# A change to a kernel

A Trainium2 kernel in raw Bass. Each change is traced through the code before it is run; then its result is given, and at the end why.

## The inputs

From the reference program:

~~~python
kernel_name = 'mk_decoder_preln_d1_seqx_r4_61b5e3'
~~~

The reference program's inputs, by name, type and shape:

~~~text
x: float32 [16, 256, 256]
ctx_1024: float32 [16, 256, 256]
L0_attn_Wk: float32 [256, 256]
L0_attn_bk: float32 [256]
L0_attn_Wv: float32 [256, 256]
L0_attn_bv: float32 [256]
L0_attn_Wq: float32 [256, 256]
L0_attn_bq: float32 [256]
L0_xattn_Wq: float32 [256, 1024]
L0_xattn_bq: float32 [1024]
L0_xattn_Wk: float32 [256, 1024]
L0_xattn_bk: float32 [1024]
L0_xattn_Wv: float32 [256, 1024]
L0_xattn_bv: float32 [1024]
L0_xattn_Wo: float32 [1024, 256]
L0_xattn_bo: float32 [256]
L0_ffn_W_up: float32 [64, 1024]
L0_ffn_A_up: float32 [64, 64, 32]
L0_ffn_B_up: float32 [64, 64, 32]
L0_ffn_scale_up: float32 [1]
L0_ffn_bias_up: float32 [4096]
L0_ffn_W_down: float32 [64, 4096]
L0_ffn_A_down: float32 [64, 32, 64]
L0_ffn_B_down: float32 [64, 32, 64]
L0_ffn_scale_down: float32 [1]
L0_ffn_bias_down: float32 [1024]
~~~

## The kernel

This version passes the check below. Parts that the changes do not touch are left out, as marked.

~~~python
import math
from contextlib import ExitStack
import numpy as np
import concourse.bass as bass
from concourse import mybir
F32 = mybir.dt.float32
I32 = mybir.dt.int32
U32 = mybir.dt.uint32
ALU = mybir.AluOpType
ACT = mybir.ActivationFunctionType
P = 128
BATCH, SEQ, DIM = 16, 256, 256
RT = SEQ // P
CT = DIM // P
HEADS, KEY = 16, 64
PAIRS = HEADS // 2
EXPERTS, TOPK = 64, 2
TOKENS = SEQ * DIM // 1024
D1, F1 = 32, 64
UP_TOK = P // D1
UP_GROUPS = TOKENS // UP_TOK
DN_TOK = 8
DN_GROUPS = TOKENS // DN_TOK
UP_SLOTS, DN_SLOTS = 4, 3
GROUPS = UP_GROUPS + DN_GROUPS
CHOOSERS = {"pool": {"up": range(0, 2), "dn": range(0, 0)},
            "dve": {"up": range(2, 5), "dn": range(0, 8)},
            "act": {"up": range(5, 8), "dn": range(8, 16)}}
LOADED = 4
CHOOSE_PARTS = 2
LN_EPS = 1e-5
BIG = 1.0e9
TOP = 3.0e38
def at(b, per_batch, k):
    return b * per_batch + k
def hold(eng, passed, sem, value):
    eng.wait_ge(sem, value)
    eng.sem_inc(passed, 1)
def spread(ap, axis, n):
    wide = ap.unsqueeze(axis)
    shape = list(wide.shape)
    shape[axis] = n
    return wide.to_broadcast(shape)
def decoder_layer(nc, t, out):
    ctx = ExitStack()
    with ctx:
        def sb(name, shape, dt=F32):
            return ctx.enter_context(nc.sbuf_tensor(name, shape, dt))
        def sem(name):
            return ctx.enter_context(nc.semaphore(name))
# ... lines 51 to 74 left out
        x = sb("x", [P, RT, DIM])
        x1 = sb("x1", [P, RT, DIM])
        x2 = sb("x2", [P, RT, DIM])
        ctxT = sb("ctxT", [P, CT, SEQ])
# ... lines 79 to 92 left out
        pair = [shared[:, 4, i * 256:(i + 1) * 256].rearrange("p (t d) -> p t d", t=RT) for i in (0, 1)]
        fpower = sb("fpower", [P, RT])
        fnorm = sb("fnorm", [P, RT])
        fscale = sb("fscale", [P, RT])
# ... lines 97 to 103 left out
        pre = [pre_both[i * F1:(i + 1) * F1, :] for i in (0, 1)]
        own = sb("own", [P, TOKENS * D1])
        A_UP, B_UP = TOPK * UP_TOK * F1, TOPK * F1
        A_DN, B_DN = DN_TOK * TOPK * D1, DN_TOK // 2 * TOPK * D1
        chosen_up = [sb(f"chosen_up{i}", [P, A_UP + B_UP]) for i in range(UP_SLOTS)]
        chosen_dn = [sb(f"chosen_dn{i}", [P, A_DN + B_DN]) for i in range(DN_SLOTS)]
        yT = sb("yT", [P, CT, SEQ])
        W = [sb(f"W{i}", [P, A_DN // 2]) for i in (0, 1)]
        top_val = sb("top_val", [F1, 8])
        top_idx = sb("top_idx", [F1, 8], U32)
        gap = sb("gap", [F1, 1])
        egap = sb("egap", [F1, 1])
        den = sb("den", [F1, 1])
        prob = sb("prob", [F1, TOPK])
        place = sb("place", [F1, TOPK])
        route_diag = sb("route_diag", [F1, 2 * TOKENS * TOPK])
        pm = sb("pm", [P, TOKENS])
        offsets = sb("offsets", [1, TOKENS * TOPK], I32)
        wnat = h[:, 0:1536].rearrange("p (i j c) -> p i j c", i=3, j=2)
        dft = h[:, 1536:2048].rearrange("p (j f) -> p j f", j=2)
        bv_wide = h[:, 2048:3072].rearrange("p (m n) -> p m n", m=PAIRS)
        bnat = h[:, 3072:3078].rearrange("p (j i) -> p j i", j=2)
        bo_row = h[0:1, 3328:3584]
        def bank(name):
            return ctx.enter_context(nc.psum_tensor(name, [P, 512], F32))
        TR, S0, S1, PT, O, FA, FB, G = (bank(n) for n in ("TR", "S0", "S1", "PT", "O", "FA", "FB", "G"))
        S, F, X = [S0, S1], [FA, FB], [O, TR]
        k_banks = v_banks = [S0, S1, PT, O]
        q_banks = [PT, O, FA, FB]
        fourier_tables, key_tables, attn_tables, ffn_tables = (
            sem("fourier_tables"), sem("key_tables"), sem("attn_tables"), sem("ffn_tables"))
        folded, folded_kept, bv_spread, bias_made, vals_ones, exponents = (
            sem("folded"), sem("folded_kept"), sem("bv_spread"), sem("bias_made"), sem("vals_ones"), sem("exponents"))
        x_loaded, ctx_loaded, out_stored = sem("x_loaded"), sem("ctx_loaded"), sem("out_stored")
        ln_stats = [sem(f"ln{i}_stats") for i in (1, 2, 3)]
        ln_moments = [sem(f"ln{i}_moments") for i in (1, 2, 3)]
        ln_rstd = [sem(f"ln{i}_rstd") for i in (1, 2, 3)]
        ln_done = [sem(f"ln{i}_done") for i in (1, 2, 3)]
        xn_turned, xnT_ready = sem("xn_turned"), sem("xnT_ready")
        proj_done = sem("proj_done")
        proj_kept = sem("proj_kept")
        straight, crossed, lane_fixed = sem("straight"), sem("crossed"), sem("lane_fixed")
        summed, Q_ready, Qsq_ready = sem("summed"), sem("Q_ready"), sem("Qsq_ready")
        inverse_done, fpower_kept = sem("inverse_done"), sem("fpower_kept")
        fnorm_step, fscale_ready = sem("fnorm_step"), sem("fscale_ready")
        x1_done, x1_biased, x2_done = sem("x1_done"), sem("x1_biased"), sem("x2_done")
# ... lines 150 to 155 left out
        chosen_act, chosen_dve, chosen_pool = sem("chosen_act"), sem("chosen_dve"), sem("chosen_pool")
        zeroed, x2_biased = sem("zeroed"), sem("x2_biased")
        logits_done, top_found, gap_exp = sem("logits_done"), sem("top_found"), sem("gap_exp")
        gap_ready, route_step, route_ready = sem("gap_ready"), sem("route_step"), sem("route_ready")
        route_spread, pm_ready, offsets_ready = sem("route_spread"), sem("pm_ready"), sem("offsets_ready")
        first_done, W_ready, second_done = sem("first_done"), sem("W_ready"), sem("second_done")
        hidden_in, h_ready, y_kept = sem("hidden_in"), sem("h_ready"), sem("y_kept")
        y_turned, out_ready = sem("y_turned"), sem("out_ready")
        result_free = sem("result_free")
        passed = sem("passed")
        FOURIER_LOADS = 6
        KEY_LOADS = 6
        ATTN_LOADS = 4
        FFN_LOADS = 9
        block = ctx.enter_context(nc.Block())
        def own_parts(n, il):
            dst = own[n * D1:(n + 1) * D1, :].rearrange("j (g n r c i) -> j n i c g r", n=UP_TOK, r=4, c=CT, i=4)
            src = xn3T[il * D1:(il + 1) * D1, :, :].rearrange("j c (g n r) -> j n c g r", n=UP_TOK, r=4)
            return dst[:, n, il], src[:, n]
        def share_of(name, layer):
            units = CHOOSERS[name][layer]
            return units, units.start * (UP_GROUPS if layer == "up" else DN_GROUPS)
        def fetch_offsets(held, kind, n, name):
            layer, g, step = ("up", n, 2 * F1) if n < UP_GROUPS else ("dn", n - UP_GROUPS, 2 * D1)
            if g % LOADED:
                return
            units, first = share_of(name, layer)
            first += g * len(units)
            values = nc.values_load_multi_w_load_instructions(
                offsets[0:1, first:first + LOADED * len(units)], engines=[kind], min_val=0, max_val=(EXPERTS - 1) * step,
                skip_runtime_bounds_check_because="an index of one of 64 logits times the table's step")[1]
            for i, value in enumerate(values):
                later, unit = divmod(i, len(units))
                held[later, units[unit]] = value
        def choose_up(copy, held, g, units):
            to = chosen_up[g % UP_SLOTS]
            for unit in units:
                n, k = divmod(unit, TOPK)
                a, b = (k * UP_TOK + n) * F1, A_UP + k * F1
                dst = to[n * D1:(n + 1) * D1, a:a + F1]
                dst = bass.AP(dst.tensor, dst.offset, [dst.ap[0], [b - a, 2], [1, F1]])
                src = experts_up[:, bass.ds(held[g % LOADED, unit], 2 * F1)]
                last = copy(dst, src.rearrange("p (m c) -> p m c", m=2))
            return last
        def choose_dn(copy, held, g, units):
            to = chosen_dn[g % DN_SLOTS]
            for unit in units:
                n, k = divmod(unit, TOPK)
                u, half = n // 2, n % 2
                a, b = ((u * TOPK + k) * 2 + half) * D1, A_DN + (u * TOPK + k) * D1
                dst = to[half * F1:(half + 1) * F1, a:a + D1]
                dst = bass.AP(dst.tensor, dst.offset, [dst.ap[0], [b - a, 2], [1, D1]])
                src = experts_dn[:, bass.ds(held[g % LOADED, unit], 2 * D1)]
                last = copy(dst, src.rearrange("p (m c) -> p m c", m=2))
            return last
        def both_halves(run, eng):
            run(0, None)
            with eng.Fori(0, BATCH - 1) as c:
                run(c + 1, c)
            run(None, BATCH - 1)
        ORDER = [("ln3_stats", None), ("ln1_stats", None), ("ln3", None), ("ln1", None),
                 ("k_proj", 0), ("k_proj", 1), ("k_proj", 2), ("ln3_turn", None), ("ln1_turn", None), ("k_proj", 3),
                 ("logits_up", None), ("route_top_up", None), ("f_proj", None),
                 ("product_kv", None), ("route_up", None), ("choose", (0, 0)), ("cumulate", None), ("v_proj", 0),
                 ("choose", (1, 0)), ("product_q", None), ("v_proj", 1), ("choose", (2, 0))]
        beside_up = {0: [("v_proj", 2)], 1: [("v_proj", 3), ("Q", None)], 3: [("inverse", None)], 5: [("power", None)],
                     6: [("fpower", None)], 7: [("x1", 0)], 8: [("x1", 1)],
                     9: [("ln2_stats", 0)], 10: [("ln2_stats", 1)], 12: [("ln2", 0)], 13: [("ln2", 1), ("ln2_turn", None)],
                     15: [("q_proj", 0)], 16: [("q_proj", 1)]}
        for g in range(UP_GROUPS + 1):
            ORDER.append(("up", g))
            if g + 3 < UP_GROUPS:
                ORDER.append(("choose", (g + 3, 0)))
            ORDER += beside_up.get(g, [])
        ORDER += [("logits_dn", None), ("route_top_dn", None)]
        for i in range(HEADS + 4):
            ORDER.append(("head", i))
            if i == 0:
                ORDER += [("q_proj", 2), ("route_dn", None)]
            if i == 1:
                ORDER.append(("q_proj", 3))
            if 2 <= i < 2 + 2 * DN_GROUPS:
                ORDER.append(("choose", (UP_GROUPS + (i - 2) // 2, i % 2)))
            if i >= 5:
                ORDER.append(("dn_second" if i % 2 == 0 else "dn_first", (i - 5) // 2))
        ORDER += [("wo", 0), ("dn_second", DN_GROUPS - 1), ("wo", 1), ("final", None), ("wo_add", None)]
        FFN_STEPS = {"ln3_stats", "ln3", "ln3_turn", "x2_bias", "logits_up", "route_top_up", "route_up", "choose", "up",
                     "logits_dn", "route_top_dn", "route_dn", "dn_first", "dn_second", "final"}
        def go(steps, b, c):
            for name, n in ORDER:
                which = c if name in FFN_STEPS else b
                if which is None or name not in steps:
                    continue
                if n is None:
                    steps[name](which)
                else:
                    steps[name](which, n)
        @block.sync
# ... lines 254 to 258 left out
            def load(b):
                if not isinstance(b, int) or b > 0:
                    sp.wait_ge(x1_done, at(b, 2, 0))
                    sp.wait_ge(proj_done, at(b, 15, -4))
                sp.dma_start(x[:, :, :], t["x"][b].rearrange("(t p) c -> p t c", p=P)).then_inc(x_loaded, 16)
                sp.dma_start(ctxT[:, :, :], t["ctxT"][b].rearrange("(t p) s -> p t s", p=P)).then_inc(ctx_loaded, 16)
            def store(c):
                sp.wait_ge(out_ready, at(c, 1, 1))
                sp.dma_start(out[c].rearrange("(t p) c -> p t c", p=P), xn3[:, :, :]).then_inc(out_stored, 16)
                sp.wait_ge(out_stored, at(c, 16, 16))
                sp.sem_inc(result_free, 1)
# ... lines 270 to 295 left out
        def _(pool):
# ... lines 297 to 303 left out
            def deviation(b, k):
                hold(pool, passed, ln_moments[k], at(b, 2, 2))
                pool.tensor_scalar(var_eps[:, k, :], moments[:, k, :, 1], LN_EPS, None, ALU.add).then_inc(ln_rstd[k], 1)
                pool.wait_ge(ln_rstd[k], at(b, 2, 1))
                pool.tensor_tensor(rstd[:, k, :], var_eps[:, k, :], inv_root[:, :], ALU.pow).then_inc(ln_rstd[k], 1)
            def fpower_root(b):
                pool.wait_ge(fpower_kept, at(b, 1, 1))
                pool.tensor_tensor(fnorm[:, :], fpower[:, :], root[:, :], ALU.pow).then_inc(fnorm_step, 1)
                hold(pool, passed, fnorm_step, at(b, 2, 1))
                pool.tensor_scalar(fnorm[:, :], fnorm[:, :], 1e-9, None, ALU.add).then_inc(fnorm_step, 1)
            def cross(b, k, left, left_sem, left_n, right):
                pool.wait_ge(left_sem, left_n)
                pool.wait_ge(proj_kept, at(b, 26, 12 + 2 * k))
                pool.tensor_tensor(prodB[:, 0:256], left[:, 0:256], right[:, 256:512], ALU.mult).then_inc(crossed, 1)
                pool.tensor_tensor(prodB[:, 256:512], left[:, 256:512], right[:, 0:256], ALU.mult).then_inc(crossed, 1)
                pool.wait_ge(straight, at(b, 2, k + 1))
                hold(pool, passed, crossed, at(b, 4, 2 * k + 2))
                to, zero = (0, 256) if k == 0 else (256, 0)
                pool.tensor_copy(prodB[0:1, to:to + 256], prodA[0:1, 256:512]).then_inc(lane_fixed, 1)
                pool.memset(prodB[0:1, zero:zero + 256], 0.0).then_inc(lane_fixed, 1)
                hold(pool, passed, lane_fixed, at(b, 6, 3 * k + 2))
                pool.memset(prodA[0:1, 256:512], 0.0).then_inc(lane_fixed, 1)
            def bias_x1(b):
                pool.wait_ge(ln_done[1], at(b, 2, 2))
                pool.wait_ge(bias_made, 1)
                pool.tensor_tensor(x1[:, :, :], x1[:, :, :], spread(out_bias[:, :], 1, RT), ALU.add).then_inc(x1_biased, 1)
            def bias_x2(c):
                pool.wait_ge(ffn_tables, 16 * FFN_LOADS)
                pool.wait_ge(ln_done[2], at(c, 2, 2))
                pool.tensor_tensor(x2[:, :, :], x2[:, :, :], spread(bias_dn[:, :], 1, RT), ALU.add).then_inc(x2_biased, 1)
            held = {}
            def choose(c, n_part):
                n = n_part[0]
                if n < UP_GROUPS:
                    fetch_offsets(held, mybir.EngineType.Pool, n, "pool")
                    if n >= UP_SLOTS:
                        hold(pool, passed, second_done, at(c, GROUPS, n - UP_SLOTS + 1))
                    choose_up(pool.tensor_copy, held, n, CHOOSERS["pool"]["up"]).then_inc(chosen_pool, 1)
            def route_up(c):
                hold(pool, passed, offsets_ready, at(c, 2, 1))
# ... lines 344 to 350 left out
        def _(act):
# ... lines 352 to 361 left out
            def k_proj(b, r):
                act.wait_ge(proj_done, at(b, 15, r + 1))
                for i in range(2):
                    m = 2 * r + i
                    act.activation(kT[:, m, :], k_banks[r][:, i * 256:(i + 1) * 256], ACT.Identity,
                                   bias=bk[:, m:m + 1]).then_inc(proj_kept, 1)
            def keep_xnT(b, k):
                act.wait_ge(xn_turned, at(b, 2, k))
                act.copy(xnT[:, :, :], TR[:, :].rearrange("p (c s) -> p c s", c=CT)).then_inc(xnT_ready, 1)
            def f_proj(b):
                for i, (dst, s) in enumerate(((kF, S0), (vF, S1), (qF, PT))):
                    act.wait_ge(proj_done, at(b, 15, 5 + i))
                    for half in range(2):
                        act.activation(dst[:, half * 256:(half + 1) * 256], s[:, half * 256:(half + 1) * 256],
                                       ACT.Identity, bias=bf[:, half, i:i + 1]).then_inc(proj_kept, 1)
            def v_proj(b, r):
                if isinstance(b, int) and r == 0:
                    act.wait_ge(vals_ones, 2)
                act.wait_ge(proj_done, at(b, 15, 8 + r))
                act.copy(vals[:, r // 2, (r % 2) * 8:(r % 2) * 8 + 8, 0:KEY],
                         v_banks[r][:, :].rearrange("p (h d) -> p h d", d=KEY)).then_inc(proj_kept, 1)
            def inverse(b):
                act.wait_ge(Q_ready, at(b, 2, 2))
                act.activation(Qsq, Q, ACT.Square).then_inc(Qsq_ready, 1)
            def q_proj(b, r):
                act.wait_ge(proj_done, at(b, 15, 12 + r))
                for i in range(2):
                    m = 2 * r + i
                    act.activation(qT[:, m, :], q_banks[r][:, i * 256:(i + 1) * 256], ACT.Identity,
                                   bias=bq_neg[:, m:m + 1], scale=-1.0 / math.sqrt(KEY)).then_inc(proj_kept, 1)
            def head(b, i):
                e = i - 2
# ... lines 394 to 405 left out
            def ln3(c):
                act.wait_ge(xn3_turned, at(c, 1, 1))
                act.copy(xn3T[:, :, :], FA[:, :].rearrange("p (c s) -> p c s", c=CT)).then_inc(xn3T_ready, 1)
            def spread_tokens(c):
                act.wait_ge(xn3T_ready, at(c, 1, 1))
                act.wait_ge(zeroed, 1 + UP_SLOTS + DN_SLOTS)
                for n in (0, 1):
                    for il in range(4):
                        act.copy(*own_parts(n, il)).then_inc(own_act, 1)
            def route_exp(c, layer):
                act.wait_ge(gap_ready, at(c, 2, layer + 1))
                act.activation(egap[:, :], gap[:, :], ACT.Exp).then_inc(gap_exp, 1)
            def route(c, layer):
                hold(act, passed, offsets_ready, at(c, 2, layer + 1))
            held = {}
            def choose(c, n_part):
                n, part = n_part
                layer = "up" if n < UP_GROUPS else "dn"
                units = CHOOSERS["act"][layer]
                if part == 0:
                    fetch_offsets(held, mybir.EngineType.Activation, n, "act")
                if n < UP_GROUPS:
                    choose_up(act.copy, held, n, units).then_inc(chosen_act, 1)
                else:
                    g = n - UP_GROUPS
                    if g >= DN_SLOTS and part == 0:
                        hold(act, passed, second_done, at(c, GROUPS, n - DN_SLOTS + 1))
                    cut = len(units) // CHOOSE_PARTS
                    last = choose_dn(act.copy, held, g, units[:cut] if part == 0 else units[cut:])
                    if part == CHOOSE_PARTS - 1:
                        last.then_inc(chosen_act, 1)
            def up(c, g):
                if g == 0:
                    return
                g -= 1
                act.wait_ge(hidden_in, at(c, 16, g + 1))
                cols = slice(g * UP_TOK * F1, (g + 1) * UP_TOK * F1)
                act.activation(h[0:F1, cols], pre[g % 2], ACT.Gelu).then_inc(h_ready, 1)
                above = h[F1:P, cols].rearrange("p (u c) -> p u c", c=2 * F1)[:, :, 0:2 * F1 - F1 // 2]
                shifted = pre[g % 2].rearrange("p (u c) -> p u c", c=2 * F1)[:, :, F1 // 2:2 * F1]
                act.activation(above, shifted, ACT.Gelu).then_inc(h_ready, 1)
            steps = {"k_proj": k_proj, "ln1_turn": lambda b: keep_xnT(b, 1), "f_proj": f_proj, "v_proj": v_proj,
                     "inverse": inverse, "ln2_turn": lambda b: keep_xnT(b, 2), "q_proj": q_proj, "head": head,
                     "ln3_turn": ln3, "logits_up": spread_tokens, "route_top_up": lambda c: route_exp(c, 0), "route_up": lambda c: route(c, 0),
                     "up": up, "route_top_dn": lambda c: route_exp(c, 1), "route_dn": lambda c: route(c, 1),
                     "choose": choose}
            both_halves(lambda b, c: go(steps, b, c), act)
        @block.tensor
        def _(pe):
            pe.wait_ge(fourier_tables, 16 * FOURIER_LOADS)
            for i, s in enumerate((S0, S1, PT)):
                for ct in range(CT):
                    for j in range(2):
# ... lines 459 to 488 left out
            def turn(b, k):
                pe.wait_ge(ln_done[k - 1], at(b, 2, 2))
                if k == 1:
                    pe.wait_ge(pair_kept, at(b, 8, 0))
                else:
                    pe.wait_ge(x1_done, at(b, 2, 2))
                for ct in range(CT):
                    for rt in range(RT):
                        mm = pe.transpose(TR[:, ct * 256 + rt * P:ct * 256 + (rt + 1) * P],
                                          xn[:, rt, ct * P:(ct + 1) * P], ident[:, :])
                mm.then_inc(xn_turned, 1)
            def f_proj(b):
                pe.wait_ge(xnT_ready, at(b, 2, 1))
                for i, s in enumerate((S0, S1, PT)):
                    pe.wait_ge(proj_kept, at(b, 26, 2 * i + 2))
                    for half in range(2):
                        for ct in range(CT):
                            mm = pe.matmul(s[:, half * 256:(half + 1) * 256], wf[:, ct, i, half * P:(half + 1) * P],
                                           xnT[:, ct, :], start=(ct == 0), stop=(ct == CT - 1))
                    mm.then_inc(proj_done, 1)
            def v_proj(b, r):
                if r == 0:
                    pe.wait_ge(attn_tables, 16 * ATTN_LOADS)
                pe.wait_ge(proj_kept, at(b, 26, 10 + 2 * r if r < 3 else 8))
                for ct in range(CT):
                    mm = pe.matmul(v_banks[r][:, :], ctxT[:, ct, (r // 2) * P:(r // 2 + 1) * P],
                                   wv[:, ct, (r % 2) * 512:(r % 2 + 1) * 512], start=(ct == 0), stop=(ct == CT - 1))
                mm.then_inc(proj_done, 1)
            def inverse(b):
                pe.wait_ge(Q_ready, at(b, 2, 2))
                pe.wait_ge(proj_kept, at(b, 26, 18))
                for rt in range(RT):
                    for half in range(2):
                        pe.matmul(O[:, rt * 256:(rt + 1) * 256], Q[:, half * 256 + rt * P:half * 256 + (rt + 1) * P],
                                  idft[:, half, :], start=(half == 0), stop=(half == 1))
            def power(b):
                pe.wait_ge(Qsq_ready, at(b, 1, 1))
                for rt in range(RT):
                    for half in range(2):
                        mm = pe.matmul(TR[:, rt:rt + 1], Qsq[:, half * 256 + rt * P:half * 256 + (rt + 1) * P],
                                       bin_weight[:, :], start=(half == 0), stop=(half == 1))
                mm.then_inc(inverse_done, 1)
            def q_proj(b, r):
                if r == 0:
                    pe.wait_ge(xnT_ready, at(b, 2, 2))
                if r == 1:
                    pe.wait_ge(x1_done, at(b, 2, 2))
                elif r == 0:
                    pe.wait_ge(proj_kept, at(b, 26, 17))
                for i in range(2):
                    m = 2 * r + i
# ... lines 540 to 543 left out
            def head(b, i):
                e = i - 3
                if 0 <= e < HEADS:
                    if e % 2 == 0:
                        pe.wait_ge(probsT_act, at(b, 8, e // 2 + 1))
                    else:
                        pe.wait_ge(probsT_dve, at(b, 8, e // 2 + 1))
                e = i - 2
# ... lines 552 to 556 left out
                if i < HEADS:
                    m, lo = i // 2, (i % 2) * KEY
                    if i % 4 == 0:
                        pe.wait_ge(proj_kept, at(b, 26, 20 + i // 2))
                    pe.matmul(S[i % 2][:, 0:P], qT[lo:lo + KEY, m, 0:P], kT[lo:lo + KEY, m, 0:P], start=True, stop=True)
                    pe.matmul(S[i % 2][:, P:3 * P], qT[lo:lo + KEY, m, P:2 * P], kT[lo:lo + KEY, m, :],
                              start=True, stop=True).then_inc(scores_done, 1)
                e = i - 3
                if 0 <= e < HEADS:
                    m = e // 2
                    if e % 2 == 0 and m >= 2:
                        pe.wait_ge(pair_kept, at(b, 8, m - 1))
                    to, o = X[m % 2], (e % 2) * RT * (KEY + 1)
                    p = probsT[e % 2]
                    pe.matmul(to[:, o:o + KEY + 1], p[:, 0:P], vals[:, 0, e, :], start=True, stop=True)
                    o += KEY + 1
                    pe.matmul(to[:, o:o + KEY + 1], p[:, P:2 * P], vals[:, 0, e, :], start=True, stop=False)
                    pe.matmul(to[:, o:o + KEY + 1], p[:, 2 * P:3 * P], vals[:, 1, e, :], start=False, stop=True)\
                      .then_inc(pv_done, 1)
                if i >= 5 and i % 2 == 1:
                    turn_pair(b, (i - 5) // 2)
            def turn_pair(b, m):
                pe.wait_ge(pair_normed, at(b, 8, m + 1))
                for rt in range(RT):
                    mm = pe.transpose(X[m % 2][:, rt * P:(rt + 1) * P], pair[m % 2][:, rt, :], ident[:, :])
                mm.then_inc(pair_turned, 1)
            def wo_proj(b, rt):
                for m in range(PAIRS):
                    if rt == 0 and m in (0, PAIRS - 1):
                        pe.wait_ge(pair_kept, at(b, 8, PAIRS - 1 if m == 0 else PAIRS))
                    mm = pe.matmul(O[:, rt * 256:(rt + 1) * 256], qT[:, m, rt * P:(rt + 1) * P], wo[:, m, :],
                                   start=(m == 0), stop=(m == PAIRS - 1))
                mm.then_inc(wo_done, 1)
            def ln3(c):
                pe.wait_ge(ln_done[2], at(c, 2, 2))
                for ct in range(CT):
                    for rt in range(RT):
                        mm = pe.transpose(FA[:, ct * 256 + rt * P:ct * 256 + (rt + 1) * P],
                                          xn3[:, rt, ct * P:(ct + 1) * P], ident[:, :])
                mm.then_inc(xn3_turned, 1)
            def logits_up(c):
                pe.wait_ge(xn3T_ready, at(c, 1, 1))
                pe.wait_ge(ffn_tables, 16 * FFN_LOADS)
                for r in range(UP_TOK):
                    for ct in range(CT):
                        n = r * CT + ct
                        rows = xn3T[:, ct, :].rearrange("p (n r) -> p r n", r=UP_TOK)[:, r, :]
                        mm = pe.matmul(G[0:F1, 0:EXPERTS], rows, r_up[:, n, :], start=(n == 0), stop=(n == 2 * UP_TOK - 1))
                mm.then_inc(logits_done, 1)
            def logits_dn(c):
                pe.wait_ge(h_ready, at(c, 32, 32))
                cols = h[:, :].rearrange("p (n two q) -> p two q n", n=TOKENS, two=2)
                for q in range(F1 // 2):
                    mm = pe.matmul(G[0:F1, 0:EXPERTS], cols[:, 0, q, :], r_dn[:, q, :], start=(q == 0), stop=(q == F1 // 2 - 1))
                mm.then_inc(logits_done, 1)
            def route(c, layer):
                pe.wait_ge(route_ready, at(c, 4, 2 * layer + 2))
                pe.matmul(G[:, 128:384], ones[0:F1, :], route_diag[:, :], start=True, stop=True).then_inc(route_spread, 1)
            def up(c, g):
                if g < UP_GROUPS:
                    pe.wait_ge(chosen_act, at(c, GROUPS, g + 1))
                    pe.wait_ge(chosen_dve, at(c, GROUPS, g + 1))
                    pe.wait_ge(chosen_pool, at(c, UP_GROUPS, g + 1))
                    if g == 0:
                        pe.wait_ge(own_act, at(c, 8, 8))
                        pe.wait_ge(own_dve, at(c, 8, 8))
                    pe.matmul(F[g % 2][:, 0:B_UP], own[:, g * P:(g + 1) * P], chosen_up[g % UP_SLOTS][:, A_UP:A_UP + B_UP],
                              start=True, stop=True).then_inc(first_done, 1)
                if g >= 1:
                    g -= 1
                    pe.wait_ge(W_ready, at(c, GROUPS, g + 1))
                    if g >= 2:
                        pe.wait_ge(hidden_in, at(c, 16, g - 1))
                    else:
                        pe.wait_ge(pm_ready, at(c, 6, 4))
                    n = UP_TOK * F1
                    for k in range(TOPK):
                        mm = pe.matmul(G[g % 2 * F1:(g % 2 + 1) * F1, 0:n], W[g % 2][:, k * F1:(k + 1) * F1],
                                       chosen_up[g % UP_SLOTS][:, k * n:(k + 1) * n], start=(k == 0), stop=(k == TOPK - 1))
                    mm.then_inc(second_done, 1)
            def dn_first(c, g):
                pe.wait_ge(chosen_act, at(c, GROUPS, UP_GROUPS + g + 1))
                hold(pe, passed, chosen_dve, at(c, GROUPS, UP_GROUPS + g + 1))
                w = TOPK * D1
                for u in range(DN_TOK // 2):
                    both = h[:, (g * DN_TOK // 2 + u) * 2 * F1:(g * DN_TOK // 2 + u + 1) * 2 * F1]
                    for half, token in enumerate((both[0:F1, 0:F1], both[F1:P, F1 // 2:F1 // 2 + F1])):
                        rows = slice(half * F1, (half + 1) * F1)
                        mm = pe.matmul(F[g % 2][rows, u * w:(u + 1) * w], token,
                                       chosen_dn[g % DN_SLOTS][rows, A_DN + u * w:A_DN + (u + 1) * w], start=True, stop=True)
                mm.then_inc(first_done, 1)
            def dn_second(c, g):
                pe.wait_ge(W_ready, at(c, GROUPS, UP_GROUPS + g + 1))
                if g >= 2:
                    pe.wait_ge(y_kept, at(c, 32, 4 * g - 4))
                else:
                    pe.wait_ge(pm_ready, at(c, 6, 6))
                for u in range(DN_TOK // 2):
                    for k in range(TOPK):
                        n = u * TOPK + k
                        mm = pe.matmul(G[g % 2 * F1:g % 2 * F1 + D1, u * 2 * D1:(u + 1) * 2 * D1], W[g % 2][:, n * D1:(n + 1) * D1],
                                       chosen_dn[g % DN_SLOTS][:, n * 2 * D1:(n + 1) * 2 * D1],
                                       start=(k == 0), stop=(k == TOPK - 1))
                mm.then_inc(second_done, 1)
            def final(c):
                pe.wait_ge(y_kept, at(c, 32, 32))
                for rt in range(RT):
                    for ct in range(CT):
                        mm = pe.transpose(FA[:, rt * 256 + ct * P:rt * 256 + (ct + 1) * P],
                                          yT[:, ct, rt * P:(rt + 1) * P], ident[:, :])
                mm.then_inc(y_turned, 1)
            steps = {"k_proj": k_proj, "ln1_turn": lambda b: turn(b, 1), "f_proj": f_proj, "v_proj": v_proj,
                     "inverse": inverse, "power": power, "ln2_turn": lambda b: turn(b, 2), "q_proj": q_proj, "head": head, "wo": wo_proj,
                     "ln3_turn": ln3, "logits_up": logits_up, "route_up": lambda c: route(c, 0), "up": up,
                     "logits_dn": logits_dn, "route_dn": lambda c: route(c, 1), "dn_first": dn_first,
# ... lines 672 to 674 left out
        def _(dve):
            dve.wait_ge(key_tables, 16 * KEY_LOADS)
            dve.tensor_copy(bv_wide, spread(bv[:, :], 2, P)).then_inc(bv_spread, 1)
            def ln_moments_of(b, k, src, rts=range(RT)):
                for rt in rts:
                    dve.bn_stats(stats[:, k, rt, :], src[:, rt, :]).then_inc(ln_stats[k], 1)
                for rt in rts:
                    hold(dve, passed, ln_stats[k], at(b, 2, rt + 1))
                    dve.bn_aggr(moments[:, k, rt, :], stats[:, k, rt, :]).then_inc(ln_moments[k], 1)
            def layernorm(b, k, src, dst, rts=range(RT)):
                if 0 in rts:
                    dve.wait_ge(ln_rstd[k], at(b, 2, 2))
                for rt in rts:
                    dve.tensor_scalar(dst[:, rt, :], src[:, rt, :], moments[:, k, rt, 0:1], rstd[:, k, rt:rt + 1],
                                      ALU.subtract, ALU.mult).then_inc(ln_done[k], 1)
            def ln1_stats(b):
                dve.wait_ge(x_loaded, at(b, 16, 16))
                ln_moments_of(b, 0, x)
            def product_kv(b):
                dve.wait_ge(proj_kept, at(b, 26, 12))
                dve.tensor_tensor(prodA, kF, vF, ALU.mult).then_inc(straight, 1)
            def cumulate(b):
                dve.wait_ge(lane_fixed, at(b, 6, 3))
                dve.tensor_tensor_scan(KV[:, 0:256], prodA[:, 0:256], prodA[:, 256:512], 0.0, ALU.add, ALU.subtract)\
                   .then_inc(summed, 1)
                dve.tensor_tensor_scan(KV[:, 256:512], prodB[:, 0:256], prodB[:, 256:512], 0.0, ALU.add, ALU.add)\
                   .then_inc(summed, 1)
            def product_q(b):
                dve.wait_ge(summed, at(b, 2, 2))
                dve.wait_ge(proj_kept, at(b, 26, 14))
                dve.tensor_tensor(prodA, KV, qF, ALU.mult).then_inc(straight, 1)
            def spectrum(b):
                dve.wait_ge(lane_fixed, at(b, 6, 6))
                dve.tensor_tensor(Q[:, 0:256], prodA[:, 0:256], prodA[:, 256:512], ALU.add).then_inc(Q_ready, 1)
                dve.tensor_tensor(Q[:, 256:512], prodB[:, 256:512], prodB[:, 0:256], ALU.subtract).then_inc(Q_ready, 1)
            def fpower_keep(b):
                dve.wait_ge(inverse_done, at(b, 1, 1))
                dve.tensor_copy(fpower[:, :], TR[:, 0:RT]).then_inc(fpower_kept, 1)
            def residual1(b, rt):
                if rt == 0:
                    dve.wait_ge(fnorm_step, at(b, 2, 2))
                    dve.reciprocal(fscale[:, :], fnorm[:, :]).then_inc(fscale_ready, 1)
                    dve.wait_ge(fscale_ready, at(b, 1, 1))
                dve.scalar_tensor_tensor(x1[:, rt, :], O[:, rt * 256:(rt + 1) * 256], fscale[:, rt:rt + 1],
                                         x[:, rt, :], ALU.mult, ALU.add).then_inc(x1_done, 1)
            def ln2_stats(b, rt):
                dve.wait_ge(x1_done, at(b, 2, rt + 1))
                ln_moments_of(b, 1, x1, [rt])
# ... lines 723 to 744 left out
            def wo_add(b):
                dve.wait_ge(wo_done, at(b, 2, 2))
                dve.wait_ge(x1_biased, at(b, 1, 1))
                dve.wait_ge(out_ready, at(b, 1, 0))
                dve.tensor_tensor(x2[:, :, :], O[:, :].rearrange("p (t c) -> p t c", t=RT), x1[:, :, :], ALU.add)\
                   .then_inc(x2_done, 1)
            def ln3_stats(c):
                dve.wait_ge(x2_done, at(c, 1, 1))
                ln_moments_of(c, 2, x2)
            def ln3(c):
                dve.wait_ge(result_free, at(c, 1, 1))
                layernorm(c, 2, x2, xn3)
            def spread_tokens(c):
                dve.wait_ge(xn3T_ready, at(c, 1, 1))
                dve.wait_ge(zeroed, 1 + UP_SLOTS + DN_SLOTS)
                for n in (2, 3):
                    for il in range(4):
                        dve.tensor_copy(*own_parts(n, il)).then_inc(own_dve, 1)
            def route_top(c, layer):
                step = 2 * F1 if layer == 0 else 2 * D1
                hold(dve, passed, logits_done, at(c, 2, layer + 1))
                dve.max(top_val[:, :], G[0:F1, 0:EXPERTS]).then_inc(top_found, 1)
# ... lines 767 to 769 left out
                dve.wait_ge(top_found, at(c, 4, 2 * layer + 2))
                dve.tensor_scalar(place[:, :], top_idx[:, 0:TOPK], float(step), None, ALU.mult).then_inc(route_step, 1)
                dve.wait_ge(gap_exp, at(c, 2, layer + 1))
                dve.tensor_scalar(den[:, :], egap[:, :], 1.0, None, ALU.add).then_inc(route_step, 1)
                dve.wait_ge(route_step, at(c, 8, 4 * layer + 2))
                dve.reciprocal(prob[:, 0:1], den[:, :]).then_inc(route_step, 1)
# ... lines 776 to 783 left out
            def route_keep(c, layer):
                dve.wait_ge(route_spread, at(c, 2, layer + 1))
                n = UP_TOK if layer == 0 else DN_TOK
                groups = TOKENS // n
                of = G[0:1, 256:384].rearrange("p (g u) -> p g u", g=groups)
                for name in CHOOSERS:
                    units, start = share_of(name, "up" if layer == 0 else "dn")
                    if len(units) > 0:
                        to = offsets[:, start:start + groups * len(units)].rearrange("p (g u) -> p g u", g=groups)
                        last = dve.tensor_copy(to, of[:, :, units.start:units.stop])
                last.then_inc(offsets_ready, 1)
                n = UP_TOK if layer == 0 else 2
                width, groups = P // n, TOKENS // n
                for j in range(n):
                    rows = slice(j * width, (j + 1) * width)
                    dve.tensor_copy(pm[rows, 0:groups * TOPK].rearrange("p (g k) -> p g k", k=TOPK),
                                    G[rows, 128:256].rearrange("p (g n k) -> p n g k", n=n, k=TOPK)[:, j])\
                       .then_inc(pm_ready, 1)
            def route(c, layer):
                route_keep(c, layer)
                hold(dve, passed, offsets_ready, at(c, 2, layer + 1))
            held = {}
            def choose(c, n_part):
                n, part = n_part
                layer = "up" if n < UP_GROUPS else "dn"
                units = CHOOSERS["dve"][layer]
                if part == 0:
                    fetch_offsets(held, mybir.EngineType.DVE, n, "dve")
                if n < UP_GROUPS:
                    choose_up(dve.tensor_copy, held, n, units).then_inc(chosen_dve, 1)
                else:
                    g = n - UP_GROUPS
                    cut = len(units) // CHOOSE_PARTS
                    last = choose_dn(dve.tensor_copy, held, g, units[:cut] if part == 0 else units[cut:])
                    if part == CHOOSE_PARTS - 1:
                        last.then_inc(chosen_dve, 1)
            def weigh(c, n, width, per_group):
                up_layer = n < UP_GROUPS
                g = n if up_layer else n - UP_GROUPS
                dve.wait_ge(first_done, at(c, GROUPS, n + 1))
                if g == 0:
                    dve.wait_ge(pm_ready, at(c, 6, 4 if up_layer else 6))
                cols = per_group * width
                dve.tensor_tensor(W[g % 2][:, 0:cols].rearrange("p (s w) -> p s w", w=width),
                                  F[g % 2][:, 0:cols].rearrange("p (s w) -> p s w", w=width),
                                  spread(pm[:, g * per_group:(g + 1) * per_group], 2, width), ALU.mult).then_inc(W_ready, 1)
            def up(c, g):
                if g < UP_GROUPS:
                    weigh(c, g, F1, TOPK)
                if g >= 1:
                    g -= 1
                    dve.wait_ge(second_done, at(c, GROUPS, g + 1))
                    if g >= 2:
                        dve.wait_ge(h_ready, at(c, 32, 2 * g - 2))
                    n = UP_TOK * F1
                    side = slice(g % 2 * F1, (g % 2 + 1) * F1)
                    dve.scalar_tensor_tensor(pre[g % 2].rearrange("p (n o) -> p n o", o=F1),
                                             G[side, 0:n].rearrange("p (n o) -> p n o", o=F1),
                                             scale_up[side, 0:1], spread(bias_up[side, :], 1, UP_TOK),
                                             ALU.mult, ALU.add).then_inc(hidden_in, 1)
            def keep_y(c, g):
                dve.wait_ge(second_done, at(c, GROUPS, UP_GROUPS + g + 1))
                rows = DN_TOK * 4
                y = G[g % 2 * F1:g % 2 * F1 + D1, 0:DN_TOK * D1].rearrange("p (s c i) -> p i c s", c=CT, i=4)
                for il in range(4):
                    dve.tensor_copy(yT[il * D1:(il + 1) * D1, :, g * rows:(g + 1) * rows], y[:, il]).then_inc(y_kept, 1)
            def final(c):
                dve.wait_ge(x2_biased, at(c, 1, 1))
                dve.wait_ge(y_turned, at(c, 1, 1))
                dve.scalar_tensor_tensor(xn3[:, :, :], FA[:, :].rearrange("p (t c) -> p t c", t=RT), scale_dn[:, 0:1],
                                         x2[:, :, :], ALU.mult, ALU.add).then_inc(out_ready, 1)
            steps = {"ln1_stats": ln1_stats, "ln1": lambda b: layernorm(b, 0, x, xn), "product_kv": product_kv,
                     "cumulate": cumulate, "product_q": product_q, "Q": spectrum, "fpower": fpower_keep, "x1": residual1,
                     "ln2_stats": ln2_stats, "ln2": lambda b, rt: layernorm(b, 1, x1, xn, [rt]), "head": head, "wo_add": wo_add,
                     "ln3_stats": ln3_stats, "ln3": ln3, "logits_up": spread_tokens,
                     "route_top_up": lambda c: route_top(c, 0), "route_up": lambda c: route(c, 0), "up": up,
                     "route_top_dn": lambda c: route_top(c, 1), "route_dn": lambda c: route(c, 1),
                     "dn_first": lambda c, g: weigh(c, UP_GROUPS + g, D1, DN_TOK // 2 * TOPK), "dn_second": keep_y,
                     "final": final, "choose": choose}
            both_halves(lambda b, c: go(steps, b, c), dve)
def constants():
# ... lines 865 to 877 left out
    slopes = np.array([start * start ** i for i in range(HEADS)], np.float32)
    rel = ((SEQ - P + np.arange(P))[:, None, None] - np.arange(SEQ)[None, None, :]).astype(np.float32)
    alibi = slopes[None, :, None] * rel
    neg_bias = np.where(rel >= 0, -alibi, np.float32(BIG))
    made = {"dft": dft, "idft": inv.T, "bin_weight": weight, "neg_bias": neg_bias, "ident": np.eye(P)}
    return {k: np.ascontiguousarray(v, dtype=np.float32) for k, v in made.items()}
def kernel(**inputs):
    import concourse.bacc as bacc
    from concourse.bass_utils import run_bass_kernel_spmd
    a = {k: np.asarray(v) for k, v in inputs.items()}
    E = EXPERTS
    def columns(v):
        return v.reshape(-1, P).T
    arrays = {
        "x": a["x"],
# ... lines 893 to 896 left out
        "xbq": columns(a["L0_xattn_bq"]), "xbk": columns(a["L0_xattn_bk"]), "xbv": columns(a["L0_xattn_bv"]),
        "xbo": a["L0_xattn_bo"][None, :],
        "r_up": a["L0_ffn_W_up"].T.reshape(UP_TOK * CT, P, E).transpose(1, 0, 2),
        "r_dn": a["L0_ffn_W_down"].reshape(E, 2, F1 // 2, F1).transpose(1, 3, 2, 0).reshape(P, F1 // 2, E),
        "experts_up": np.stack([a["L0_ffn_A_up"], a["L0_ffn_B_up"]], 1).transpose(3, 0, 1, 2).reshape(D1, -1),
        "experts_dn": np.stack([a["L0_ffn_A_down"], a["L0_ffn_B_down"]], 1).transpose(3, 0, 1, 2).reshape(F1, -1),
        "bias_up": np.tile(a["L0_ffn_bias_up"].reshape(F1, F1).T, (2, 1)),
        "bias_dn": np.tile(a["L0_ffn_bias_down"].reshape(4, DIM), (P // 4, 1)),
# ... lines 905 to 909 left out
    t = {k: nc.dram_tensor(f"in_{k}", v.shape, mybir.dt.from_np(v.dtype), kind="ExternalInput").ap() for k, v in arrays.items()}
    out = nc.dram_tensor("out", (BATCH, SEQ, DIM), F32, kind="ExternalOutput").ap()
# ... lines 912 to 915 left out
~~~

## The check

Each version is built for the chip and then run in the instruction-level simulator with its race detector on. The run must end, and the outputs must be finite and agree with the reference within bounds. A version can fail by a data race, a semaphore race, a deadlock, NaN or inf, wrong values, a read of memory that it has not written, or a refusal by the build. The simulator fills memory that was never written with NaN and refuses most reads of bytes that still belong to an earlier tile.

## Change 1, to the kernel above

~~~diff
--- before.py
+++ after.py
@@ -21,7 +21,8 @@
 UP_GROUPS = TOKENS // UP_TOK
 DN_TOK = 8
 DN_GROUPS = TOKENS // DN_TOK
-UP_SLOTS, DN_SLOTS = 4, 3
+UP_SLOTS, DN_SLOTS = 5, 3
+UP_SKEW = 2
 GROUPS = UP_GROUPS + DN_GROUPS
 CHOOSERS = {"pool": {"up": range(0, 2), "dn": range(0, 0)},
             "dve": {"up": range(2, 5), "dn": range(0, 8)},
@@ -172,6 +173,9 @@
             dst = own[n * D1:(n + 1) * D1, :].rearrange("j (g n r c i) -> j n i c g r", n=UP_TOK, r=4, c=CT, i=4)
             src = xn3T[il * D1:(il + 1) * D1, :, :].rearrange("j c (g n r) -> j n c g r", n=UP_TOK, r=4)
             return dst[:, n, il], src[:, n]
+        def up_part(two, g):
+            start = g // 2 % 2 * B_UP
+            return two[g % 2][:, start:start + B_UP]
         def share_of(name, layer):
             units = CHOOSERS[name][layer]
             return units, units.start * (UP_GROUPS if layer == "up" else DN_GROUPS)
@@ -219,10 +223,9 @@
                  ("product_kv", None), ("route_up", None), ("choose", (0, 0)), ("cumulate", None), ("v_proj", 0),
                  ("choose", (1, 0)), ("product_q", None), ("v_proj", 1), ("choose", (2, 0))]
         beside_up = {0: [("v_proj", 2)], 1: [("v_proj", 3), ("Q", None)], 3: [("inverse", None)], 5: [("power", None)],
-                     6: [("fpower", None)], 7: [("x1", 0)], 8: [("x1", 1)],
-                     9: [("ln2_stats", 0)], 10: [("ln2_stats", 1)], 12: [("ln2", 0)], 13: [("ln2", 1), ("ln2_turn", None)],
-                     15: [("q_proj", 0)], 16: [("q_proj", 1)]}
-        for g in range(UP_GROUPS + 1):
+                     6: [("fpower", None)], 7: [("x1", 0), ("x1", 1)], 8: [("ln2_stats", 0), ("ln2_stats", 1)],
+                     10: [("ln2", 0), ("ln2", 1)], 11: [("ln2_turn", None)], 14: [("q_proj", 0)], 16: [("q_proj", 1)]}
+        for g in range(UP_GROUPS + UP_SKEW):
             ORDER.append(("up", g))
             if g + 3 < UP_GROUPS:
                 ORDER.append(("choose", (g + 3, 0)))
@@ -435,9 +438,9 @@
                     if part == CHOOSE_PARTS - 1:
                         last.then_inc(chosen_act, 1)
             def up(c, g):
-                if g == 0:
+                g -= UP_SKEW
+                if g < 0:
                     return
-                g -= 1
                 act.wait_ge(hidden_in, at(c, 16, g + 1))
                 cols = slice(g * UP_TOK * F1, (g + 1) * UP_TOK * F1)
                 act.activation(h[0:F1, cols], pre[g % 2], ACT.Gelu).then_inc(h_ready, 1)
@@ -620,10 +623,10 @@
                     if g == 0:
                         pe.wait_ge(own_act, at(c, 8, 8))
                         pe.wait_ge(own_dve, at(c, 8, 8))
-                    pe.matmul(F[g % 2][:, 0:B_UP], own[:, g * P:(g + 1) * P], chosen_up[g % UP_SLOTS][:, A_UP:A_UP + B_UP],
+                    pe.matmul(up_part(F, g), own[:, g * P:(g + 1) * P], chosen_up[g % UP_SLOTS][:, A_UP:A_UP + B_UP],
                               start=True, stop=True).then_inc(first_done, 1)
-                if g >= 1:
-                    g -= 1
+                g -= UP_SKEW
+                if g >= 0:
                     pe.wait_ge(W_ready, at(c, GROUPS, g + 1))
                     if g >= 2:
                         pe.wait_ge(hidden_in, at(c, 16, g - 1))
@@ -631,7 +634,7 @@
                         pe.wait_ge(pm_ready, at(c, 6, 4))
                     n = UP_TOK * F1
                     for k in range(TOPK):
-                        mm = pe.matmul(G[g % 2 * F1:(g % 2 + 1) * F1, 0:n], W[g % 2][:, k * F1:(k + 1) * F1],
+                        mm = pe.matmul(G[g % 2 * F1:(g % 2 + 1) * F1, 0:n], up_part(W, g)[:, k * F1:(k + 1) * F1],
                                        chosen_up[g % UP_SLOTS][:, k * n:(k + 1) * n], start=(k == 0), stop=(k == TOPK - 1))
                     mm.then_inc(second_done, 1)
             def dn_first(c, g):
@@ -823,15 +826,14 @@
                 dve.wait_ge(first_done, at(c, GROUPS, n + 1))
                 if g == 0:
                     dve.wait_ge(pm_ready, at(c, 6, 4 if up_layer else 6))
-                cols = per_group * width
-                dve.tensor_tensor(W[g % 2][:, 0:cols].rearrange("p (s w) -> p s w", w=width),
-                                  F[g % 2][:, 0:cols].rearrange("p (s w) -> p s w", w=width),
+                to, first = (up_part(W, g), up_part(F, g)) if up_layer else (W[g % 2][:, :], F[g % 2][:, 0:A_DN // 2])
+                dve.tensor_tensor(to.rearrange("p (s w) -> p s w", w=width), first.rearrange("p (s w) -> p s w", w=width),
                                   spread(pm[:, g * per_group:(g + 1) * per_group], 2, width), ALU.mult).then_inc(W_ready, 1)
             def up(c, g):
                 if g < UP_GROUPS:
                     weigh(c, g, F1, TOPK)
-                if g >= 1:
-                    g -= 1
+                g -= UP_SKEW
+                if g >= 0:
                     dve.wait_ge(second_done, at(c, GROUPS, g + 1))
                     if g >= 2:
                         dve.wait_ge(h_ready, at(c, 32, 2 * g - 2))
~~~

### Trace

1. The diff, in order.
 - `UP_SLOTS` goes 4 to 5 and `UP_SKEW = 2` is new: one more `chosen_up` buffer, and `zeroed` targets of 9.
 - `up_part` is new: columns 0:128 or 128:256 of `two[g % 2]`.
 - `beside_up` moves x1, ln2 and q_proj; the up loop has 18 trips.
 - ACT `up`: the Gelu of group g-2 instead of g-1.
 - PE `up`: the first matmul goes to `up_part(F, g)`; the second is for g-2 and reads `up_part(W, g)`.
 - DVE `weigh` uses `up_part` for W and F; DVE `up` does the hidden step of g-2.

2. Shapes. `TOKENS` = 64, `UP_TOK` = 4, `UP_GROUPS` = 16, `DN_GROUPS` = 8, `B_UP` = 128, `A_DN // 2` = 256. W tiles are 256 wide, so both halves fit; F banks hold 512 fp32. For the down layer, 8 slots of 32 columns make 256, equal to `W[g % 2][:, :]`. For the up layer, 2 slots of 64 make 128. `chosen_up4` adds 640 × 4 = 2560 bytes per partition; the total cannot be formed because allocations are left out. The lines that increment `zeroed` are left out too, so whether they follow `UP_SLOTS` is not visible.

3. `chosen_up` reuse. Does `choose(n)` overwrite a slot still being read? Its previous user is n-5. `choose(g+3)` follows `up(g)`, so the previous user is g-2.
 - DVE `up(g)` has waited `second_done` for group g-2, count g-1.
 - ACT `up(g)` has waited `hidden_in` ≥ g-1, which DVE raises only after that second matmul.
 - Pool holds on `second_done` at n-5+1 = g-1.
 With n = 5: g = 2, previous user 0, count 1. With n = 15: g = 12, previous user 10, count 11. All three choosers are covered.

4. W bytes. `weigh(g)` writes the half last used by group g-4. DVE `up(g-1)` has already waited `second_done` for group g-3, so group g-4's second matmul has finished. Closed.

5. F bytes. `first(g)` writes the columns last used by g-4. PE `up(g-1)` waited `W_ready` at (g-3)+1 = g-2, so the weighs through g-3 are complete. No byte is overwritten early.

6. F banks. Is DVE's read of the other half ordered against this write? The bank is `F[g % 2]` for both g and g-2, on all 128 partitions. The old PE ran `first(g-1)`, then waited `W_ready` ≥ g-1 for `second(g-2)`, then issued `first(g)`; that wait put `weigh(g-2)` before `first(g)`. Now the wait for `weigh(g-2)` stands after `first(g)`, inside the same `up(g)`.

 First trips by hand:
 - PE `up(0)`: `first(0)` writes FA columns 0:128, `first_done` 1. g-2 is negative, so there is no second matmul.
 - PE `up(1)`: `first(1)` writes FB columns 0:128. Again no second matmul and no `W_ready` wait.
 - PE `up(2)`: waits `chosen_act`, `chosen_dve`, `chosen_pool` ≥ 3, then `first(2)` writes FA columns 128:256. Only then does it wait `W_ready` ≥ 1.
 - DVE `up(0)`: waits `first_done` ≥ 1, then `weigh(0)` reads FA columns 0:128.

 Could the chosen counts stand in for the missing edge? `choose(2)` is in ORDER before `up(0)`, so `chosen_dve` reaches 3 before `weigh(0)` is issued. ACT needs nothing from `weigh(0)` before `choose(2)`, and Pool's `choose(2)` takes no hold because 2 < 5. Between `up(0)` and `up(2)` PE also runs `v_proj` 2 and 3, which wait on `proj_kept` 14 and 8, raised by ACT from f_proj and k_proj. None follows `weigh(0)`.

 Nothing orders `first(2)` and `weigh(0)`.

7. The middle trips. At g = 8, PE `up(7)` waited `W_ready` 6, covering weighs 0 to 5. `first(8)` writes FA; `weigh(6)` reads FA. `chosen_dve` ≥ 9 comes from `choose(8)`, issued after `up(5)` and before DVE `up(6)`, so it does not cover `weigh(6)`. The `hidden_in` wait in PE `up(7)`, for group 5, is 4, older still. The gap repeats through g = 15, whose `first(15)` in FB meets `weigh(13)`.

8. Does disjoint column use excuse it? The Trainium skill's PSUM page says a TensorE write and a VectorE read of one bank × 32-partition quadrant at once raise a collision even on disjoint columns, and that guarding goes by bank × quadrant rather than by address. `up_part` separates columns only: bytes 0 to 511 against 512 to 1023 of one 2 KiB bank, in all four quadrants. G differs: `side` rows 0:64 and 64:128 are separate quadrants, so `second(g)` beside the hidden read of g-1 is legal. The has_written bits do no harm here, since each first product is a single matmul and clearing bits leaves data.

9. Remaining places.
 - G: `second(g)` waits `hidden_in` ≥ g-1, so the same rows from g-2 have been read.
 - `pre`: the hidden step of g waits `h_ready` ≥ 2g-2, the Gelus through g-2.
 - Last trips: `up(16)` and `up(17)` run seconds 14 and 15, with `W_ready` 15 and 16, so `q_proj(2)` into FA comes after `weigh(14)`.
 - Moved ln2: both `x1` parts precede `ln2_stats`, and `ln2_turn` waits for `ln_done` and `x1_done`; Pool's place for the deviation is left out.
 - Deadlock: `first(g)` needs `choose(g)`, after `up(g-3)`, whose waits reach only group g-5. No cycle appears.

10. Weighing. The byte hazards close; the bank hazard does not. The lost edge between `weigh(g-2)` and `first(g)` leaves two engines on FA or FB unordered from g = 2 onward. In steady state PE can reach `first(g)` while DVE is still in `weigh(g-2)`. The expected failure is a PSUM bank conflict reported as a race. The residual doubt is whether the detector counts disjoint columns of one bank, and the unseen `zeroed` lines.

Verdict before the run: it fails with a data race (chance of passing: 20 in 100).

### Result

The version failed with a data race.

~~~text
PsumBankConflict: PSUM bank conflict (core 0): PE WRITE(FA) and the earlier DVE READ(FA) both use PSUM bank 5, partitions 0-31, and nothing orders them: the earlier instruction is DVE instruction #162 and engine PE is only synchronized with DVE instructions through #161.
Prior Instruction I-5176 : DVE TensorTensor wait:S[pm_ready]>=R[DVE_tmp_5173] out=[dt.float32@W0_set:[[256, 128], [1, 128]]] in=[dt.float32@FA_set:[[512, 128], [1, 128]], dt.float32@pm_set:[[64, 128], [1, 2], [0, 64]]] op=AluOpType.mult  update:S[W_ready]++1
Current Instruction I-3731 :  PE Matmult wait:S[chosen_pool]>=R[PE_tmp_3728] out=[dt.float32@FA_set+128:[[512, 128], [1, 128]]] in=[dt.float32@chosen_up2_set+512:[[640, 128], [1, 128]], dt.float32@own_set+256:[[2048, 128], [1, 128]]] start_tensor_calc=True stop_tensor_calc=True tile_size=(128, 128) tile_position=(0, 0)  update:S[first_done]++1
~~~

## Trying a fix

Step 6 found this. The PE write of `FA` from column 128 out of `chosen_up2` is `first(2)`; DVE #162, reading `FA` and `pm` into `W0`, is `weigh(0)`. PE knows DVE only through #161. The `W_ready` wait must stand before the first product.

~~~diff
--- before.py
+++ after.py
@@ -617,4 +617,6 @@
                 pe.matmul(G[:, 128:384], ones[0:F1, :], route_diag[:, :], start=True, stop=True).then_inc(route_spread, 1)
             def up(c, g):
+                if g >= UP_SKEW:
+                    pe.wait_ge(W_ready, at(c, GROUPS, g - UP_SKEW + 1))
                 if g < UP_GROUPS:
                     pe.wait_ge(chosen_act, at(c, GROUPS, g + 1))
@@ -628,5 +630,4 @@
                 g -= UP_SKEW
                 if g >= 0:
-                    pe.wait_ge(W_ready, at(c, GROUPS, g + 1))
                     if g >= 2:
                         pe.wait_ge(hidden_in, at(c, 16, g - 1))
~~~

PE now waits for `weigh(g-2)`, count g-1, before `first(g)` touches the same bank, and `second(g-2)` keeps the same protection. `weigh(g-2)` needs only `first(g-2)`, issued two trips earlier, and its pipeline predecessors, so no cycle appears. Trips 16 and 17 keep their waits, so the later `FA` and `FB` users stay covered. The remaining risk is a second fault in the moved steps or in left-out lines, such as those raising `zeroed`. Chance of passing: 89 in 100.

The patched version passed the check.

The run confirms that one `W_ready` wait ahead of the first product is enough, with no deadlock or second fault; the patched version was not run on a chip. The patch cures the fault, giving up the overlap of `first(g)` with `weigh(g-2)`. "must stand" is too strong, since separate banks would also do. With this order the column split of `F` could go; the split of `W` is still needed.

## Why change 1 failed

The rule that decides the case is in the Trainium skill's PSUM page: two engines that use one bank and quadrant must be guarded, whatever columns they touch. Before the change, PE's `W_ready` wait for group g-2, in `up(g-1)`, stood ahead of `first(g)`. A chip would be harmed whenever the two accesses overlap: the page reports `PSUM_COLLISION` and wrong reads even on disjoint columns.

The trace in hindsight. The forecast before the first run was right. Steps 6 and 8 decided it: the lost edge, and the rule by bank and quadrant. The run settles step 10's doubt whether disjoint columns of one bank count.

One step is false and one overstates. Step 9 says of `up(g-3)` that its "waits reach only group g-5". On DVE, `up(g-3)` starts with the weigh of group g-3, which waits `first_done` at g-2, so the waits reach group g-3. No cycle follows, since `first(g-3)` does not need `choose(g)`.

Step 7's "The gap repeats through g = 15", and with it step 10's "from g = 2 onward", miss an exception at g = 12. In trips that also run the steps of batch b, PE's `ln2_turn` stands before `up(12)` and waits `ln_done`, which DVE raises after `weigh(10)`, so `first(12)` is ordered there.

The `zeroed` increments and Pool's deviation order rested on left-out lines, as steps 2 and 9 say. The patched version keeps `UP_SLOTS` at 5 and the moved steps, and it passes, so `zeroed` does reach the 9 that the printed waits ask for and Pool's order does not deadlock.

To carry over. When a skew moves a consumer's wait behind a later write, recheck each PSUM buffer by bank and quadrant: splitting a bank by columns replaces no lost wait between TensorE and VectorE.
